# A change to a kernel

A Trainium2 kernel in raw Bass. Each change is traced through the code before it is run; then its result is given, and at the end why.

## The inputs

From the reference program:

~~~python
kernel_name = 'mk_seq_postln_d1_jaxref_r4_5dff55'
~~~

The reference program's inputs, by name, type and shape:

~~~text
L0_attn_x: float32 [4, 1024, 256]
L0_attn_in_proj_w: float32 [768, 256]
L0_attn_in_proj_b: float32 [768]
L0_attn_out_proj_w: float32 [256, 256]
L0_attn_out_proj_b: float32 [256]
L0_ffn_router_weight: float32 [16, 256]
L0_ffn_e_bias: float32 [16]
L0_ffn_gate_w: float32 [16, 128, 256]
L0_ffn_up_w: float32 [16, 128, 256]
L0_ffn_down_w: float32 [16, 256, 128]
L0_ffn_sh_gate_w: float32 [256, 256]
L0_ffn_sh_up_w: float32 [256, 256]
L0_ffn_sh_down_w: float32 [256, 256]
~~~

## The kernel

This version passes the check below. Parts that the changes do not touch are left out, as marked.

~~~python
import concourse.bass as bass
from concourse import mybir
from contextlib import ExitStack
F32 = mybir.dt.float32
F16 = mybir.dt.float16
ALU = mybir.AluOpType
ACT = mybir.ActivationFunctionType
AX = mybir.AxisListType
P = 128
B, S, D = 4, 1024, 256
T = B * S
H, HD = 16, 16
WIN = 64
NE, I, NSH, TOPK = 16, 128, 2, 4
NX = NE + NSH
EPS = 1e-5
CH = 512
NC = T // CH
NT = CH // P
KD = D // P
NH2 = S // CH
WSC = 64.0
BIG = 32768.0
HG = 4
NG = H // HG
NR = B * NG
VW = HG * (HD + 1)
MR = 112
SLOTS = [(qc, kt, max(qc * CH, kt * P - WIN)) for qc in range(NH2) for kt in range(S // P)
         if kt * P - WIN < (qc + 1) * CH]
NSL = len(SLOTS)
# ... lines 32 to 35 left out
        for piece, (lo, hi) in enumerate([(0, min(w, CH)), (CH, w)]):
# ... lines 37 to 40 left out
UNITS = max_units()
NU = len(UNITS)
NEEDS = [0, next(u for u, (t, _, _, hi, _) in enumerate(UNITS) if t * P >= CH or hi > CH)]
SECOND = next(u for u, (t, *_) in enumerate(UNITS) if t * P >= CH)
TAIL = 5
def share(slot):
    cols = [(qc + 1) * CH - q0 for qc, _, q0 in SLOTS]
    lo, hi = (NU * sum(cols[:n]) // sum(cols) for n in (slot, slot + 1))
    return [((n - TAIL) % NU, n >= TAIL) for n in range(lo, hi)]
def settle(eng, sem):
    eng.sem_inc(sem, 1)
def wait(eng, sem, value):
    if not (isinstance(value, int) and value <= 0):
        eng.wait_ge(sem, value)
def rounds(eng, n, body):
    body(0, 0, 0)
    body(1, 1, 0)
    with eng.Fori(1, n // 2 - 1) as i:
        body(i * 2, 0, i)
        body(i * 2 + 1, 1, i)
    body(n - 2, 0, n // 2 - 1)
    body(n - 1, 1, n // 2 - 1, last=True)
def attention_moe(nc, x, xT, winT, bqkT, bvr, woutT, bout, rwT, ebias, gwT, uwT, dwT, sgT, suT, sdT, out):
    with ExitStack() as ctx:
        q_dram = nc.dram_tensor("q_dram", [2, B * D // 2, NH2, 2, CH], F16).ap()
        k_dram = nc.dram_tensor("k_dram", [2, B * D // 2, NH2, 2, CH], F16).ap()
        c_dram = nc.dram_tensor("c_dram", [NE, T], F32).ap()
        banks = [ctx.enter_context(nc.psum_tensor(f"bank{i}", [P, CH], F32)) for i in range(8)]
        def keep(name, shape, dt):
            return ctx.enter_context(nc.sbuf_tensor(name, shape, dt))
        def opener(where, prefix):
            def sb(name, shape, dt):
                return where.enter_context(nc.sbuf_tensor(prefix + name, shape, dt))
            def sems(names):
                return {n: where.enter_context(nc.semaphore(prefix + n)) for n in names.split()}
            return sb, sems
        ident = keep("ident", [P, P], F32)
        o_all = keep("o_all", [P, NH2, NR, NT, HG * HD], F32)
        wh = {"g": keep("gh", [P, KD, NX, I], F16), "u": keep("uh", [P, KD, NX, I], F16), "d": keep("dh", [P, NX, D], F16)}
        wl = {"g": keep("gl", [P, KD, NX, I], F16), "u": keep("ul", [P, KD, NX, I], F16), "d": keep("dl", [P, NX, D], F16)}
        with ExitStack() as att:
            v_all = att.enter_context(nc.sbuf_tensor("v_all", [P, NR, S // P, VW], F32))
            with ExitStack() as st:
                projection(nc, *opener(st, "p_"), banks, ident, v_all, q_dram, k_dram, xT, winT, bqkT, bvr)
            with ExitStack() as st:
                attention(nc, *opener(st, "a_"), banks, ident, v_all, o_all, wh, wl, q_dram, k_dram,
                          gwT, uwT, dwT, sgT, suT, sdT)
        with ExitStack() as st:
            experts(nc, *opener(st, "e_"), banks, ident, o_all, wh, wl, c_dram, x, woutT, bout, rwT, ebias, out)
def projection(nc, sb, sems, banks, ident, v_all, q_dram, k_dram, xT, winT, bqkT, bvr):
    stage = sb("stage", [P, KD, 3 * D], F32)
    winh = sb("winh", [P, KD, 3 * D], F16)
    winl = sb("winl", [P, KD, 3 * D], F16)
    bqk = sb("bqk", [P, 4], F32)
    bqs = sb("bqs", [P, 4], F32)
    bv = sb("bv", [P, NG, HG * HD], F32)
    xf = [sb(f"xf{p}", [P, KD, CH], F32) for p in range(2)]
    xh = [sb(f"xh{p}", [P, KD, CH], F16) for p in range(2)]
    xl = [sb(f"xl{p}", [P, KD, CH], F16) for p in range(2)]
    qkf = [sb(f"qkf{m}", [P, CH], F32) for m in range(4)]
    qk16 = [sb(f"qk16{p}", [P, 2, 4, CH], F16) for p in range(2)]
    s = sems("""w_loaded b_loaded w_hi w_lo bias_done ident_zero ident_done ones_done x_loaded0 x_loaded1 x_hi
        x_split proj_ready qk_f32 qk_hi qk_lo v_done qk_written0 qk_written1 settled""")
    x_loaded = [s["x_loaded0"], s["x_loaded1"]]
    qk_written = [s["qk_written0"], s["qk_written1"]]
    NM = 6
    with nc.Block() as block:
        @block.sync
        def _(sp):
            def load_x(c, p):
                sp.dma_start(xf[p][:], xT[:, bass.ds(c * CH, CH)].rearrange("(k p) t -> p k t", p=P))\
                  .then_inc(x_loaded[p], 16)
            load_x(0, 0)
            for k in range(KD):
                sp.dma_start(stage[:, k, :], winT.rearrange("(k p) n -> p k n", p=P)[:, k]).then_inc(s["w_loaded"], 16)
            sp.dma_start(bqk[:], bqkT).then_inc(s["b_loaded"], 16)
            sp.dma_start(bv[:].rearrange("p g n -> p (g n)"), bvr.partition_broadcast(P)).then_inc(s["b_loaded"], 16)
            load_x(1, 1)
            def body(c, p, k, last=False):
                if not (isinstance(c, int) and c >= NC - 2):
                    sp.wait_ge(s["x_split"], c + 1)
                    load_x(c + 2, p)
                sp.wait_ge(s["qk_lo"], c * 4 + 4)
                settle(sp, s["settled"])
                for part in range(2):
                    for m in range(4):
                        dst = (q_dram, k_dram)[m // 2][part, bass.ds(k * (D // 2) + (m % 2) * HD * HG, HD * HG), p]
                        sp.dma_start(dst, qk16[p][:, part, m, :])\
                          .then_inc(qk_written[p], 16)
            rounds(sp, NC, body)
            for p in range(2):
                sp.wait_ge(qk_written[p], 128 * (NC // 2))
        @block.gpsimd
        def _(pool):
            pool.memset(ident[:], 0.0).then_inc(s["ident_zero"], 1)
            pool.memset(v_all[:, :, :, HG * HD:VW], 1.0).then_inc(s["ones_done"], 1)
            pool.wait_ge(s["ident_zero"], 1)
            pool.affine_select(out=ident[:], in_=ident[:], compare_op=ALU.not_equal, fill=1.0, base=0,
                               pattern=[[-1, P]], channel_multiplier=1).then_inc(s["ident_done"], 1)
            def split_x(c, p):
                pool.wait_ge(s["x_hi"], c + 1)
                settle(pool, s["settled"])
                pool.tensor_tensor(xl[p][:], xf[p][:], xh[p][:], op=ALU.subtract).then_inc(s["x_split"], 1)
            def body(c, p, k, last=False):
                if not last:
                    split_x(c + 1, 1 - p)
                for m in range(4):
                    pool.wait_ge(s["qk_hi"], c * 4 + m + 1)
                    pool.tensor_tensor(qk16[p][:, 1, m, :], qkf[m][:], qk16[p][:, 0, m, :], op=ALU.subtract)\
                        .then_inc(s["qk_lo"], 1)
            split_x(0, 0)
            rounds(pool, NC, body)
        @block.tensor
        def _(pe):
            pe.wait_ge(s["w_lo"], 1)
            def body(c, p, k, last=False):
                pe.wait_ge(s["x_split"], c + 1)
                for m in range(NM):
                    bank = banks[m]
                    if m < 4:
                        wait(pe, s["qk_f32"], c * 4 - 4 + m + 1)
                    else:
                        wait(pe, s["v_done"], c * NT - NT + 2 * (m - 3))
                    for half in range(1 if m < 4 else 2):
                        n = 0
                        for w, xx in ((winh, xh[p]), (winh, xl[p]), (winl, xh[p])):
                            for kk in range(KD):
                                if m < 4:
                                    mm = pe.matmul(bank[:], w[:, kk, m * P:m * P + P], xx[:, kk, :],
                                                   start=(n == 0), stop=(n == 5))
                                else:
                                    lo = (2 * (m - 4) + half) * P
                                    mm = pe.matmul(bank[:, half * D:half * D + D], xx[:, kk, lo:lo + P],
                                                   w[:, kk, 2 * D:3 * D], start=(n == 0), stop=(n == 5))
                                n += 1
                    mm.then_inc(s["proj_ready"], 1)
            rounds(pe, NC, body)
        @block.scalar
        def _(act):
            def hi_x(c, p, k):
                act.wait_ge(x_loaded[p], k * 16 + 16)
                wait(act, s["proj_ready"], (c - 1) * NM)
                act.copy(xh[p][:], xf[p][:]).then_inc(s["x_hi"], 1)
            act.wait_ge(s["w_loaded"], 16 * KD)
            act.mul(winh[:], stage[:], WSC).then_inc(s["w_hi"], 1)
            hi_x(0, 0, 0)
            act.wait_ge(s["b_loaded"], 32)
            act.mul(bqs[:, 0:2], bqk[:, 0:2], HD ** -0.5).then_inc(s["bias_done"], 1)
            act.copy(bqs[:, 2:4], bqk[:, 2:4]).then_inc(s["bias_done"], 1)
            act.wait_ge(s["bias_done"], 2)
            def body(c, p, k, last=False):
                if not last:
                    hi_x(c + 1, 1 - p, k + p)
                for m in range(4):
                    act.wait_ge(s["proj_ready"], c * NM + m + 1)
                    wait(act, s["qk_lo"], c * 4 - 4 + m + 1)
                    scale = (HD ** -0.5 if m < 2 else 1.0) / WSC
                    act.activation(qkf[m][:], banks[m][:], ACT.Identity, bias=bqs[:, m:m + 1], scale=scale)\
                       .then_inc(s["qk_f32"], 1)
            rounds(act, NC, body)
        @block.vector
        def _(dve):
            dve.wait_ge(s["w_hi"], 1)
            dve.scalar_tensor_tensor(winl[:], stage[:], WSC, winh[:], op0=ALU.mult, op1=ALU.subtract)\
               .then_inc(s["w_lo"], 1)
            dve.wait_ge(s["b_loaded"], 32)
            def body(c, p, k, last=False):
                for m in range(4):
                    dve.wait_ge(s["qk_f32"], c * 4 + m + 1)
                    if m == 0:
                        wait(dve, qk_written[p], k * 128)
                    dve.tensor_copy(qk16[p][:, 0, m, :], qkf[m][:]).then_inc(s["qk_hi"], 1)
                for j in range(NT):
                    dve.wait_ge(s["proj_ready"], c * NM + 5 + j // 2)
                    dve.scalar_tensor_tensor(v_all[:, bass.ds(k * NG, NG), p * NT + j, 0:HG * HD],
                                             banks[4 + j // 2][:, (j % 2) * D:(j % 2) * D + D]
                                             .rearrange("p (g n) -> p g n", g=NG), 1.0 / WSC, bv[:],
                                             op0=ALU.mult, op1=ALU.add).then_inc(s["v_done"], 1)
            rounds(dve, NC, body)
def attention(nc, sb, sems, banks, ident, v_all, o_all, wh, wl, q_dram, k_dram, gwT, uwT, dwT, sgT, suT, sdT):
    QS = [sb(f"QS{p}", [P, NH2, HG, CH], F16) for p in range(2)]
    KS = [sb(f"KS{p}", [P, NH2, HG // 2, CH], F16) for p in range(2)]
    VG = [sb(f"VG{p}", [P, S // P, VW], F32) for p in range(2)]
    PT = [[sb(f"PT{p}{h}", [P, CH], F32) for h in range(HG)] for p in range(2)]
# ... lines 225 to 232 left out
    s = sems("""zeroed stack_zero tri_done stack_const otb_zero stacked00 stacked01 stacked10 stacked11 negmax00 negmax01 negmax10 negmax11 v_copied s_ready
# ... lines 234 to 238 left out
    sbank, stbank, otbank, aux = banks[0:3], banks[3:6], banks[6], banks[7]
    NRAW = 2 * KD + 1
    NST = NSL * HG
    LAST_OF = [max(u for u in range(NST) if u % 3 == n) for n in range(3)]
    HALF = [max(i for i, sl in enumerate(SLOTS) if sl[0] == qc) for qc in range(NH2)]
    FIRST = 1 + max(i for i, (qc, kt, _) in enumerate(SLOTS) if qc == 0 or kt < CH // P)
    MAXT, OTT = [FIRST, 1], [HALF[0] + 3, 2]
    def parts(w):
        return (w[:, 0:KD * I].rearrange("p (k i) -> p k i", k=KD),
                w[:, KD * I:2 * KD * I].rearrange("p (k i) -> p k i", k=KD), w[:, 2 * KD * I:])
    def split_of(w, n):
        return (w["g"][:, :, bass.ds(n, 1), :].squeeze(2), w["u"][:, :, bass.ds(n, 1), :].squeeze(2),
                w["d"][:, bass.ds(n, 1), :].squeeze(1))
    with nc.Block() as block:
        @block.sync
        def _(sp):
            def stack(G, p, half):
                for e in range(2):
                    for dst, src, n, both_at, one_at in ((QS[p], q_dram, HG // 2, 0, 2 * HD), (KS[p], k_dram, 0, HD, 0)):
                        a = src[:, bass.ds(G * (2 * HD) + e * HD, HD), half].rearrange("s d i t -> s d (i t)")
                        to = dst[:, half, n * e:n * e + 2, :].rearrange("p i t -> p (i t)")
                        at = 64 * e + both_at
                        sp.dma_start(to[at:at + 2 * HD], a).then_inc(stacked[half][p], 16)
                        at = 64 * e + one_at
                        sp.dma_start(to[at:at + HD], a[0]).then_inc(stacked[half][p], 16)
            def load_raw(n, p):
                wait(sp, s["w_lo"], (n - 1) * 3)
                g, u, d = parts(raw[p])
                if isinstance(n, int) and n < NSH:
                    gs, us = (a.rearrange("(k p) (e i) -> k p e i", p=P, i=I)[:, :, n, :] for a in (sgT, suT))
                    src = sdT.rearrange("(e i) n -> e i n", i=I)[n]
                else:
                    gs, us = (a[:, bass.ds(n - NSH, 1), :].squeeze(1).rearrange("(k p) i -> k p i", p=P)
                              for a in (gwT, uwT))
                    src = dwT[:, bass.ds(n - NSH, 1), :].squeeze(1)
                for kk in range(KD):
                    sp.dma_start(g[:, kk, :], gs[kk]).then_inc(raw_loaded[p], 16)
                    sp.dma_start(u[:, kk, :], us[kk]).then_inc(raw_loaded[p], 16)
                sp.dma_start(d, src).then_inc(raw_loaded[p], 16)
            def put_max(G, p, half):
                sp.wait_ge(s["mT_done"], G * NH2 + half + 1)
                sp.dma_start(QS[p][MR:MR + 1, half, :, :].rearrange("o h t -> o (h t)"), mT[half][:])\
                  .then_inc(negmax[half][p], 16)
            sp.wait_ge(s["stack_const"], 4)
            for G in range(2):
                for half in range(NH2):
                    stack(G, G, half)
            for n in range(NSH):
                load_raw(n, n)
            put_max(0, 0, 0)
            def body(G, p, k, last=False):
                more = not (isinstance(G, int) and G >= NR - 2)
                put_max(G, p, 1)
                load_raw(G + NSH, p)
                if more:
                    sp.wait_ge(s["st_ready"], G * NST + FIRST * HG)
                    stack(G + 2, p, 0)
                if not last:
                    put_max(G + 1, 1 - p, 0)
                if more:
                    sp.wait_ge(s["st_ready"], G * NST + NST)
                    stack(G + 2, p, 1)
            rounds(sp, NR, body)
        @block.gpsimd
        def _(pool):
            pool.memset(idb[:], 0.0).then_inc(s["zeroed"], 1)
            pool.memset(tri[:], 0.0).then_inc(s["zeroed"], 1)
            pool.memset(triT[:], 0.0).then_inc(s["zeroed"], 1)
            pool.wait_ge(s["zeroed"], 3)
            pool.affine_select(out=idb[:], in_=idb[:], compare_op=ALU.not_equal, fill=BIG, base=0,
                               pattern=[[-1, P]], channel_multiplier=1).then_inc(s["tri_done"], 1)
            pool.affine_select(out=tri[:], in_=tri[:], compare_op=ALU.is_ge, fill=-BIG, base=0,
                               pattern=[[-1, P]], channel_multiplier=1).then_inc(s["tri_done"], 1)
            pool.affine_select(out=triT[:], in_=triT[:], compare_op=ALU.is_ge, fill=-BIG, base=0,
                               pattern=[[1, P]], channel_multiplier=-1).then_inc(s["tri_done"], 1)
            def copy_v(G, p):
                wait(pool, s["pv_done"], (G - 1) * NSL)
                settle(pool, s["settled"])
                pool.tensor_copy(VG[p][:], v_all[:, bass.ds(G, 1), :, :].squeeze(1)).then_inc(s["v_copied"], 1)
            def body(G, p, k, last=False):
                if not last:
                    copy_v(G + 1, 1 - p)
            copy_v(0, 0)
            rounds(pool, NR, body)
        @block.tensor
        def _(pe):
            def scores(G, p, k, u):
                t, piece, lo, hi, heads = UNITS[u]
                bank = sbank[u % 3]
                for half in range(NH2):
                    if u == NEEDS[half]:
                        pe.wait_ge(stacked[half][p], k * 128 + 128)
                wait(pe, s["max_done"], G * NU + u - 2)
                for n, h in enumerate(heads):
                    at = n * (hi - lo)
                    m0, m1 = max(lo, P * t + WIN), hi
                    mm = pe.matmul(bank[:, at:at + hi - lo], QS[p][0:MR, t // NT, h, t % NT * P:t % NT * P + P],
                                   KS[p][0:MR, piece, h % 2, 0:hi - lo], start=True, stop=(m1 <= m0))
                    if m1 > m0:
                        mm = pe.matmul(bank[:, at + m0 - lo:at + hi - lo], idb[:],
                                       tri[:, m0 - P * t - WIN:m1 - P * t - WIN], start=False, stop=True)
                mm.then_inc(s["s_ready"], 1)
# ... lines 341 to 384 left out
            pe.wait_ge(s["tri_done"], 3)
            for u in range(NU - TAIL):
                scores(0, 0, 0, u)
            maxT(0, 0)
            pe.wait_ge(s["otb_zero"], 1)
            def body(G, p, k, last=False):
                def some_scores(units):
                    for u, ahead in units:
                        if not ahead:
                            scores(G, p, k, u)
                        elif not last:
                            scores(G + 1, 1 - p, k + p, u)
                for i in range(NSL):
                    rest = share(i)
                    for h in range(HG):
                        scoresT(G, p, k, i, h)
                        some_scores(rest[h:h + 1])
                    some_scores(rest[HG:])
                    if i:
                        weighted(G, p, i - 1)
                    if i == MAXT[1]:
                        maxT(G, 1)
                    if i == OTT[1] and not (isinstance(G, int) and G == 0):
                        outT(G - 1, 1)
                    if i == OTT[0]:
                        outT(G, 0)
                    if i == MAXT[0] and not last:
                        maxT(G + 1, 0)
                weighted(G, p, NSL - 1)
# ... lines 414 to 416 left out
        def _(act):
            def split_hi(n, p, k):
                act.wait_ge(raw_loaded[p], (k + 1) * 16 * NRAW)
                for src, dst in zip(parts(raw[p]), split_of(wh, n)):
                    act.mul(dst, src, WSC).then_inc(s["w_hi"], 1)
            def exp(G, p, i, h):
                qc, kt, q0 = SLOTS[i]
                u = i * HG + h
                act.wait_ge(s["st_ready"], G * NST + u + 1)
                if h == 0:
                    wait(act, s["pv_done"], G * NSL + i - 1)
                w = (qc + 1) * CH - q0
                act.activation(PT[(p + i) % 2][h][:, 0:w], stbank[u % 3][:, 0:w], ACT.Exp).then_inc(s["exp_done"], 1)
            def out_copy(G, qc):
                act.wait_ge(s["pv_done"], G * NSL + HALF[qc] + 1)
                wait(act, s["ott_ready"], G * NH2 + qc)
                act.copy(OTs[:], otbank[:]).then_inc(s["ot_done"], 1)
            def mT_copy(G, p, k, half):
                act.wait_ge(s["mT_ready"], G * NH2 + half + 1)
                if not (isinstance(G, int) and G == 0):
                    act.wait_ge(negmax[half][1 - p], (k + p) * 16)
                act.mul(mT[half][:], aux[0:HG * NT, 0:P], -1.0).then_inc(s["mT_done"], 1)
            for n in range(NSH):
                split_hi(n, n, 0)
            mT_copy(0, 0, 0, 0)
            def body(G, p, k, last=False):
                for i in range(NSL):
                    for h in range(HG):
                        exp(G, p, i, h)
                    if i == 0 and not (isinstance(G, int) and G == 0):
                        out_copy(G - 1, NH2 - 1)
                    if i == HALF[0] + 1:
                        out_copy(G, 0)
                    if i == HALF[0]:
                        split_hi(G + NSH, p, k + 1)
                    if i == MAXT[1]:
                        mT_copy(G, p, k, 1)
                    if i == MAXT[0] and not last:
                        mT_copy(G + 1, 1 - p, k + p, 0)
            rounds(act, NR, body)
            out_copy(NR - 1, NH2 - 1)
        @block.vector
        def _(dve):
            for a in (*QS, *KS):
                last_ = dve.memset(a[:], 0.0)
            last_.then_inc(s["stack_zero"], 1)
            dve.wait_ge(s["stack_zero"], 1)
            for a in KS:
                dve.memset(a[96:P], 1.0).then_inc(s["stack_const"], 2)
            dve.memset(otbank[:], 0.0).then_inc(s["otb_zero"], 1)
            def smax(G, p, u):
                t, piece, lo, hi, heads = UNITS[u]
                n, w = len(heads), hi - lo
                dve.wait_ge(s["s_ready"], G * NU + u + 1)
                if u in (0, SECOND):
                    wait(dve, s["mT_ready"], G * NH2 - 1 + (u == SECOND))
                dve.tensor_reduce(mx[:, piece, t // NT, heads[0]:heads[0] + n, t % NT],
                                  sbank[u % 3][:, 0:n * w].rearrange("p (h k) -> p h k", h=n),
                                  AX.X, ALU.max).then_inc(s["max_done"], 1)
            def both(G, half):
                dve.wait_ge(s["max_done"], G * NU + (NU if half else SECOND))
                a, b = (mx[:, n, half, :, 0 if half else NT - 1:NT] for n in range(2))
                dve.tensor_tensor(a, a, b, op=ALU.max).then_inc(s["both_max"], 1)
# ... lines 480 to 490 left out
            def split_lo(n, p):
                for i, (src, hi_, dst) in enumerate(zip(parts(raw[p]), split_of(wh, n), split_of(wl, n))):
                    dve.wait_ge(s["w_hi"], 3 * n + i + 1)
                    dve.scalar_tensor_tensor(dst, src, WSC, hi_, op0=ALU.mult, op1=ALU.subtract)\
                       .then_inc(s["w_lo"], 1)
            for u in range(NU - TAIL):
                smax(0, 0, u)
            both(0, 0)
            for n in range(NSH):
                split_lo(n, n)
            def body(G, p, k, last=False):
                for i in range(NSL):
                    for u, ahead in share(i):
                        if not ahead:
                            smax(G, p, u)
                        elif not last:
                            smax(G + 1, 1 - p, u)
                    if i == MAXT[1]:
                        both(G, 1)
                    if i == OTT[1] and not (isinstance(G, int) and G == 0):
                        normal(G - 1, 1)
                    if i == OTT[0]:
                        normal(G, 0)
                    if i == MAXT[0] - 1 and not last:
                        both(G + 1, 0)
                    if i == HALF[0] + 1:
                        split_lo(G + NSH, p)
            rounds(dve, NR, body)
            normal(NR - 1, NH2 - 1)
def experts(nc, sb, sems, banks, ident, o_all, wh, wl, c_dram, x, woutT, bout, rwT, ebias, out):
    G, U, Y, X = banks[0:2], banks[2:4], banks[4:6], banks[6:8]
    NCB, NHB = 4, 3
# ... lines 523 to 534 left out
    zz, st, mv, ve, rstd = ([sb(f"{n}{w}", [P, *shape], F32) for w in range(2)] for n, shape in
                            (("z", (NT, D)), ("st", (NT, 6)), ("mv", (NT, 2)), ("ve", (NT,)), ("rstd", (NT,))))
# ... lines 537 to 560 left out
    LAG = 2
# ... lines 562 to 565 left out
    STEPS = {0: "on", 1: "ont", 3: "y", 4: "var", 6: "norm", 7: "x1t", 9: "logits", 10: "route0", 11: "route1",
             12: "route2", 13: "route3", 14: "route4", 16: "cT"}
    with nc.Block() as block:
# ... lines 569 to 574 left out
            def load_x(c):
                wait(sp, s["z_done"], c * 2)
                sp.dma_start(xb[:], x[bass.ds(c * CH, CH), :].rearrange("(j p) n -> p j n", p=P))\
                  .then_inc(s["xb_loaded"], 16)
# ... lines 579 to 588 left out
            def body(t, first=False, last=False):
                for e in range(NE):
                    load_c(t, e)
                    if e == 8 and not first:
                        sp.wait_ge(s["out_ready"], t * NT)
                        sp.dma_start(out[bass.ds((t - 1) * CH, CH), :].rearrange("(j p) n -> p j n", p=P), oo[:])\
                          .then_inc(s["out_written"], 16)
                    if e == 4 and not last:
                        load_x2(t)
                    if e == NE - 1 and not last:
                        store_c(t + 1)
# ... lines 600 to 614 left out
        def _(pool):
            pool.memset(mhalf[:], -0.5).then_inc(s["consts"], 1)
            pool.memset(tri[:], 1.0).then_inc(s["consts"], 1)
            pool.wait_ge(s["consts"], 2)
            pool.affine_select(out=tri[:], in_=tri[:], compare_op=ALU.is_gt, fill=0.0, base=0,
                               pattern=[[1, NE], [-1, NE]], channel_multiplier=0).then_inc(s["consts"], 1)
            pool.wait_ge(s["w_loaded"], 64)
            def add_bo(c):
                pool.wait_ge(s["xb_loaded"], c * 16 + 16)
                for j in range(NT):
                    last_ = pool.tensor_tensor(xb[:, j, :], xb[:, j, :], bo[:], op=ALU.add)
                last_.then_inc(s["xb_done"], 1)
            def rstd_(w, c, var, eps, done):
                pool.wait_ge(var, c * NT + NT)
                settle(pool, s["settled"])
                pool.tensor_scalar(ve[w][:], mv[w][:, :, 1], EPS, None, op0=ALU.add).then_inc(eps, 1)
                pool.wait_ge(eps, c + 1)
                pool.tensor_tensor(rstd[w][:], ve[w][:], mhalf[:], op=ALU.pow).then_inc(done, 1)
            def first_norm(c):
                rstd_(0, c, s["var_done"], s["eps_done"], s["rstd_done"])
                pool.wait_ge(s["x1_done"], c * NT + NT)
                settle(pool, s["settled"])
                pool.tensor_copy(kept(c), tiles(x1c)).then_inc(s["x1_kept"], 1)
            def second_norm(t):
                rstd_(1, t, s["var2_done"], s["eps2_done"], s["rstd2_done"])
            add_bo(0)
            first_norm(0)
            add_bo(1)
            first_norm(1)
            with pool.Fori(2, NC) as c:
                add_bo(c)
                second_norm(c - 2)
                first_norm(c)
            second_norm(NC - 2)
            second_norm(NC - 1)
        @block.tensor
        def _(pe):
# ... lines 652 to 688 left out
            def up(t, n):
                N = t * NX + n
# ... lines 691 to 714 left out
            def body(t, first=False, last=False):
                for n in range(NX):
                    up(t, n)
                    if n >= LAG:
                        down(t, n - LAG)
                    elif not first:
                        down(t - 1, NX - LAG + n)
                    if n in STEPS and not last:
                        step(t + 1, STEPS[n])
# ... lines 724 to 730 left out
        def _(act):
# ... lines 732 to 757 left out
            def silu(t, n):
                N = t * NX + n
# ... lines 760 to 762 left out
            def high(t, n):
                N = t * NX + n
# ... lines 765 to 769 left out
            def body(t, last=False):
                for n in range(NX):
                    silu(t, n)
                    high(t, n)
                    if n in STEPS and not last:
                        step(t + 1, STEPS[n])
# ... lines 776 to 780 left out
        def _(dve):
# ... lines 782 to 818 left out
            FROM = [0, 7, 13, 20, 22, 30]
# ... lines 820 to 871 left out
            def gated(t, n):
                N = t * NX + n
# ... lines 874 to 884 left out
            def low(t, n):
                N = t * NX + n
# ... lines 887 to 908 left out
            def body(t, first=False, last=False):
                for n in range(NX):
                    if not first:
                        finish(t - 1, n)
                    gated(t, n)
                    low(t, n)
                    if n in STEPS and not last:
                        step(t + 1, STEPS[n])
# ... lines 917 to 924 left out
def kernel(**inputs):
# ... lines 926 to 954 left out
    for name, a in list(arrays.items()):
        a = np.ascontiguousarray(a)
        arrays[name] = a
        ins[name] = nc.dram_tensor(name, a.shape, mybir.dt.from_np(a.dtype), kind="ExternalInput").ap()
    out = nc.dram_tensor("out", (T, D), F32, kind="ExternalOutput").ap()
# ... lines 960 to 963 left out
~~~

## The check

Each version is built for the chip and then run in the instruction-level simulator with its race detector on. The run must end, and the outputs must be finite and agree with the reference within bounds. A version can fail by a data race, a semaphore race, a deadlock, NaN or inf, wrong values, a read of memory that it has not written, or a refusal by the build. The simulator fills memory that was never written with NaN and refuses most reads of bytes that still belong to an earlier tile. The race detector takes semaphore waits and drains, with what follows from them, as order. Queue order serves between TensorE's matmuls and transposes, except in the row-tile case below; on another engine it does not order a compute instruction's write after an earlier compute instruction's read, whatever the distance. It also counts as data races, when nothing orders them, two engines on one PSUM bank and 32-partition quadrant, reads included; two matmuls from different row tiles of one tiling mode into one bank and quadrant; and two Pool instructions in which different Q7 cores both read or both write the same 16 partitions, the cores being counted from each operand's start partition. A wait on an engine's compute instruction covers its earlier compute instructions. Most reads of SBUF or PSUM bytes last written under another tensor's name are refused, padding included.

## Change 1, to the kernel above

~~~diff
--- before.py
+++ after.py
@@ -75,153 +75,22 @@
                 return {n: where.enter_context(nc.semaphore(prefix + n)) for n in names.split()}
             return sb, sems
         ident = keep("ident", [P, P], F32)
-        o_all = keep("o_all", [P, NH2, NR, NT, HG * HD], F32)
         wh = {"g": keep("gh", [P, KD, NX, I], F16), "u": keep("uh", [P, KD, NX, I], F16), "d": keep("dh", [P, NX, D], F16)}
         wl = {"g": keep("gl", [P, KD, NX, I], F16), "u": keep("ul", [P, KD, NX, I], F16), "d": keep("dl", [P, NX, D], F16)}
-        with ExitStack() as att:
-            v_all = att.enter_context(nc.sbuf_tensor("v_all", [P, NR, S // P, VW], F32))
-            with ExitStack() as st:
-                projection(nc, *opener(st, "p_"), banks, ident, v_all, q_dram, k_dram, xT, winT, bqkT, bvr)
-            with ExitStack() as st:
-                attention(nc, *opener(st, "a_"), banks, ident, v_all, o_all, wh, wl, q_dram, k_dram,
-                          gwT, uwT, dwT, sgT, suT, sdT)
+        with ExitStack() as st:
+            o_all = attention(nc, st, banks, ident, wh, wl, q_dram, k_dram, xT, winT, bqkT, bvr,
+                              gwT, uwT, dwT, sgT, suT, sdT)
         with ExitStack() as st:
             experts(nc, *opener(st, "e_"), banks, ident, o_all, wh, wl, c_dram, x, woutT, bout, rwT, ebias, out)
-def projection(nc, sb, sems, banks, ident, v_all, q_dram, k_dram, xT, winT, bqkT, bvr):
-    stage = sb("stage", [P, KD, 3 * D], F32)
-    winh = sb("winh", [P, KD, 3 * D], F16)
-    winl = sb("winl", [P, KD, 3 * D], F16)
-    bqk = sb("bqk", [P, 4], F32)
-    bqs = sb("bqs", [P, 4], F32)
-    bv = sb("bv", [P, NG, HG * HD], F32)
-    xf = [sb(f"xf{p}", [P, KD, CH], F32) for p in range(2)]
-    xh = [sb(f"xh{p}", [P, KD, CH], F16) for p in range(2)]
-    xl = [sb(f"xl{p}", [P, KD, CH], F16) for p in range(2)]
-    qkf = [sb(f"qkf{m}", [P, CH], F32) for m in range(4)]
-    qk16 = [sb(f"qk16{p}", [P, 2, 4, CH], F16) for p in range(2)]
-    s = sems("""w_loaded b_loaded w_hi w_lo bias_done ident_zero ident_done ones_done x_loaded0 x_loaded1 x_hi
-        x_split proj_ready qk_f32 qk_hi qk_lo v_done qk_written0 qk_written1 settled""")
-    x_loaded = [s["x_loaded0"], s["x_loaded1"]]
-    qk_written = [s["qk_written0"], s["qk_written1"]]
-    NM = 6
-    with nc.Block() as block:
-        @block.sync
-        def _(sp):
-            def load_x(c, p):
-                sp.dma_start(xf[p][:], xT[:, bass.ds(c * CH, CH)].rearrange("(k p) t -> p k t", p=P))\
-                  .then_inc(x_loaded[p], 16)
-            load_x(0, 0)
-            for k in range(KD):
-                sp.dma_start(stage[:, k, :], winT.rearrange("(k p) n -> p k n", p=P)[:, k]).then_inc(s["w_loaded"], 16)
-            sp.dma_start(bqk[:], bqkT).then_inc(s["b_loaded"], 16)
-            sp.dma_start(bv[:].rearrange("p g n -> p (g n)"), bvr.partition_broadcast(P)).then_inc(s["b_loaded"], 16)
-            load_x(1, 1)
-            def body(c, p, k, last=False):
-                if not (isinstance(c, int) and c >= NC - 2):
-                    sp.wait_ge(s["x_split"], c + 1)
-                    load_x(c + 2, p)
-                sp.wait_ge(s["qk_lo"], c * 4 + 4)
-                settle(sp, s["settled"])
-                for part in range(2):
-                    for m in range(4):
-                        dst = (q_dram, k_dram)[m // 2][part, bass.ds(k * (D // 2) + (m % 2) * HD * HG, HD * HG), p]
-                        sp.dma_start(dst, qk16[p][:, part, m, :])\
-                          .then_inc(qk_written[p], 16)
-            rounds(sp, NC, body)
-            for p in range(2):
-                sp.wait_ge(qk_written[p], 128 * (NC // 2))
-        @block.gpsimd
-        def _(pool):
-            pool.memset(ident[:], 0.0).then_inc(s["ident_zero"], 1)
-            pool.memset(v_all[:, :, :, HG * HD:VW], 1.0).then_inc(s["ones_done"], 1)
-            pool.wait_ge(s["ident_zero"], 1)
-            pool.affine_select(out=ident[:], in_=ident[:], compare_op=ALU.not_equal, fill=1.0, base=0,
-                               pattern=[[-1, P]], channel_multiplier=1).then_inc(s["ident_done"], 1)
-            def split_x(c, p):
-                pool.wait_ge(s["x_hi"], c + 1)
-                settle(pool, s["settled"])
-                pool.tensor_tensor(xl[p][:], xf[p][:], xh[p][:], op=ALU.subtract).then_inc(s["x_split"], 1)
-            def body(c, p, k, last=False):
-                if not last:
-                    split_x(c + 1, 1 - p)
-                for m in range(4):
-                    pool.wait_ge(s["qk_hi"], c * 4 + m + 1)
-                    pool.tensor_tensor(qk16[p][:, 1, m, :], qkf[m][:], qk16[p][:, 0, m, :], op=ALU.subtract)\
-                        .then_inc(s["qk_lo"], 1)
-            split_x(0, 0)
-            rounds(pool, NC, body)
-        @block.tensor
-        def _(pe):
-            pe.wait_ge(s["w_lo"], 1)
-            def body(c, p, k, last=False):
-                pe.wait_ge(s["x_split"], c + 1)
-                for m in range(NM):
-                    bank = banks[m]
-                    if m < 4:
-                        wait(pe, s["qk_f32"], c * 4 - 4 + m + 1)
-                    else:
-                        wait(pe, s["v_done"], c * NT - NT + 2 * (m - 3))
-                    for half in range(1 if m < 4 else 2):
-                        n = 0
-                        for w, xx in ((winh, xh[p]), (winh, xl[p]), (winl, xh[p])):
-                            for kk in range(KD):
-                                if m < 4:
-                                    mm = pe.matmul(bank[:], w[:, kk, m * P:m * P + P], xx[:, kk, :],
-                                                   start=(n == 0), stop=(n == 5))
-                                else:
-                                    lo = (2 * (m - 4) + half) * P
-                                    mm = pe.matmul(bank[:, half * D:half * D + D], xx[:, kk, lo:lo + P],
-                                                   w[:, kk, 2 * D:3 * D], start=(n == 0), stop=(n == 5))
-                                n += 1
-                    mm.then_inc(s["proj_ready"], 1)
-            rounds(pe, NC, body)
-        @block.scalar
-        def _(act):
-            def hi_x(c, p, k):
-                act.wait_ge(x_loaded[p], k * 16 + 16)
-                wait(act, s["proj_ready"], (c - 1) * NM)
-                act.copy(xh[p][:], xf[p][:]).then_inc(s["x_hi"], 1)
-            act.wait_ge(s["w_loaded"], 16 * KD)
-            act.mul(winh[:], stage[:], WSC).then_inc(s["w_hi"], 1)
-            hi_x(0, 0, 0)
-            act.wait_ge(s["b_loaded"], 32)
-            act.mul(bqs[:, 0:2], bqk[:, 0:2], HD ** -0.5).then_inc(s["bias_done"], 1)
-            act.copy(bqs[:, 2:4], bqk[:, 2:4]).then_inc(s["bias_done"], 1)
-            act.wait_ge(s["bias_done"], 2)
-            def body(c, p, k, last=False):
-                if not last:
-                    hi_x(c + 1, 1 - p, k + p)
-                for m in range(4):
-                    act.wait_ge(s["proj_ready"], c * NM + m + 1)
-                    wait(act, s["qk_lo"], c * 4 - 4 + m + 1)
-                    scale = (HD ** -0.5 if m < 2 else 1.0) / WSC
-                    act.activation(qkf[m][:], banks[m][:], ACT.Identity, bias=bqs[:, m:m + 1], scale=scale)\
-                       .then_inc(s["qk_f32"], 1)
-            rounds(act, NC, body)
-        @block.vector
-        def _(dve):
-            dve.wait_ge(s["w_hi"], 1)
-            dve.scalar_tensor_tensor(winl[:], stage[:], WSC, winh[:], op0=ALU.mult, op1=ALU.subtract)\
-               .then_inc(s["w_lo"], 1)
-            dve.wait_ge(s["b_loaded"], 32)
-            def body(c, p, k, last=False):
-                for m in range(4):
-                    dve.wait_ge(s["qk_f32"], c * 4 + m + 1)
-                    if m == 0:
-                        wait(dve, qk_written[p], k * 128)
-                    dve.tensor_copy(qk16[p][:, 0, m, :], qkf[m][:]).then_inc(s["qk_hi"], 1)
-                for j in range(NT):
-                    dve.wait_ge(s["proj_ready"], c * NM + 5 + j // 2)
-                    dve.scalar_tensor_tensor(v_all[:, bass.ds(k * NG, NG), p * NT + j, 0:HG * HD],
-                                             banks[4 + j // 2][:, (j % 2) * D:(j % 2) * D + D]
-                                             .rearrange("p (g n) -> p g n", g=NG), 1.0 / WSC, bv[:],
-                                             op0=ALU.mult, op1=ALU.add).then_inc(s["v_done"], 1)
-            rounds(dve, NC, body)
-def attention(nc, sb, sems, banks, ident, v_all, o_all, wh, wl, q_dram, k_dram, gwT, uwT, dwT, sgT, suT, sdT):
+def attention(nc, ctx, banks, ident, wh, wl, q_dram, k_dram, xT, winT, bqkT, bvr, gwT, uwT, dwT, sgT, suT, sdT):
+    def sb(name, shape, dt, where=ctx):
+        return where.enter_context(nc.sbuf_tensor(name, shape, dt))
+    def sems(names):
+        return {n: ctx.enter_context(nc.semaphore("a_" + n)) for n in names.split()}
+    v_all = sb("v_all", [P, NR, S // P, VW], F32)
     QS = [sb(f"QS{p}", [P, NH2, HG, CH], F16) for p in range(2)]
     KS = [sb(f"KS{p}", [P, NH2, HG // 2, CH], F16) for p in range(2)]
     VG = [sb(f"VG{p}", [P, S // P, VW], F32) for p in range(2)]
-    PT = [[sb(f"PT{p}{h}", [P, CH], F32) for h in range(HG)] for p in range(2)]
     idb = sb("idb", [P, P], F16)
     tri = sb("tri", [P, P], F16)
     triT = sb("triT", [P, P], F16)
@@ -230,12 +99,34 @@
     OTs = sb("OTs", [P, CH], F32)
     rec = sb("rec", [P, NT, HG], F32)
     raw = [sb(f"raw{p}", [P, 2 * KD * I + D], F32) for p in range(2)]
+    with ExitStack() as pj:
+        stage = sb("stage", [P, KD, 3 * D], F32, pj)
+        winh = sb("winh", [P, KD, 3 * D], F16, pj)
+        winl = sb("winl", [P, KD, 3 * D], F16, pj)
+        bqk = sb("bqk", [P, 4], F32, pj)
+        bqs = sb("bqs", [P, 4], F32, pj)
+        bv = sb("bv", [P, NG, HG * HD], F32, pj)
+        xf = [sb(f"xf{p}", [P, KD, CH], F32, pj) for p in range(2)]
+        xh = [sb(f"xh{p}", [P, KD, CH], F16, pj) for p in range(2)]
+        xl = [sb(f"xl{p}", [P, KD, CH], F16, pj) for p in range(2)]
+        qkf = [sb(f"qkf{m}", [P, CH], F32, pj) for m in range(4)]
+        qk16 = [sb(f"qk16{p}", [P, 2, 4, CH], F16, pj) for p in range(2)]
+    o_all = sb("o_all", [P, NH2, NR, NT, HG * HD], F32)
+    PT = [[sb(f"PT{p}{h}", [P, CH], F32) for h in range(HG)] for p in range(2)]
+    j = sems("""w_loaded b_loaded w_hi w_lo bias_done ident_zero ident_done ones_done x_loaded0 x_loaded1 x_hi
+        x_split proj_ready qk_f32 qk_hi qk_lo v_done qk_written0 qk_written1 """)
+    x_loaded = [j["x_loaded0"], j["x_loaded1"]]
+    qk_written = [j["qk_written0"], j["qk_written1"]]
     s = sems("""zeroed stack_zero tri_done stack_const otb_zero stacked00 stacked01 stacked10 stacked11 negmax00 negmax01 negmax10 negmax11 v_copied s_ready
         max_done both_max mT_ready mT_done st_ready exp_done pv_done ot_done ott_ready rec_done o_done
         raw_loaded0 raw_loaded1 w_hi w_lo settled""")
     stacked = [[s[f"stacked{half}{p}"] for p in range(2)] for half in range(NH2)]
     negmax = [[s[f"negmax{half}{p}"] for p in range(2)] for half in range(NH2)]
     raw_loaded = [s["raw_loaded0"], s["raw_loaded1"]]
+    NM = 6
+    pbank = [banks[3 + m % 2] for m in range(4)] + banks[5:7]
+    FIRST_S = [[range(*((NU - TAIL) * (n * NM + m + d) // (2 * NM) for d in range(2))) for m in range(NM)]
+               for n in range(2)]
     sbank, stbank, otbank, aux = banks[0:3], banks[3:6], banks[6], banks[7]
     NRAW = 2 * KD + 1
     NST = NSL * HG
@@ -243,6 +134,8 @@
     HALF = [max(i for i, sl in enumerate(SLOTS) if sl[0] == qc) for qc in range(NH2)]
     FIRST = 1 + max(i for i, (qc, kt, _) in enumerate(SLOTS) if qc == 0 or kt < CH // P)
     MAXT, OTT = [FIRST, 1], [HALF[0] + 3, 2]
+    def first_scores(c, m):
+        return FIRST_S[c - NC + 2][m] if isinstance(c, int) and c >= NC - 2 else ()
     def parts(w):
         return (w[:, 0:KD * I].rearrange("p (k i) -> p k i", k=KD),
                 w[:, KD * I:2 * KD * I].rearrange("p (k i) -> p k i", k=KD), w[:, 2 * KD * I:])
@@ -252,6 +145,26 @@
     with nc.Block() as block:
         @block.sync
         def _(sp):
+            def load_x(c, p):
+                sp.dma_start(xf[p][:], xT[:, bass.ds(c * CH, CH)].rearrange("(k p) t -> p k t", p=P))\
+                  .then_inc(x_loaded[p], 16)
+            load_x(0, 0)
+            for k in range(KD):
+                sp.dma_start(stage[:, k, :], winT.rearrange("(k p) n -> p k n", p=P)[:, k]).then_inc(j["w_loaded"], 16)
+            sp.dma_start(bqk[:], bqkT).then_inc(j["b_loaded"], 16)
+            sp.dma_start(bv[:].rearrange("p g n -> p (g n)"), bvr.partition_broadcast(P)).then_inc(j["b_loaded"], 16)
+            load_x(1, 1)
+            def project(c, p, k, last=False):
+                if not (isinstance(c, int) and c >= NC - 2):
+                    sp.wait_ge(j["x_split"], c + 1)
+                    load_x(c + 2, p)
+                sp.wait_ge(j["qk_lo"], c * 4 + 4)
+                settle(sp, s["settled"])
+                for part in range(2):
+                    for m in range(4):
+                        dst = (q_dram, k_dram)[m // 2][part, bass.ds(k * (D // 2) + (m % 2) * HD * HG, HD * HG), p]
+                        sp.dma_start(dst, qk16[p][:, part, m, :])\
+                          .then_inc(qk_written[p], 16)
             def stack(G, p, half):
                 for e in range(2):
                     for dst, src, n, both_at, one_at in ((QS[p], q_dram, HG // 2, 0, 2 * HD), (KS[p], k_dram, 0, HD, 0)):
@@ -279,10 +192,22 @@
                 sp.wait_ge(s["mT_done"], G * NH2 + half + 1)
                 sp.dma_start(QS[p][MR:MR + 1, half, :, :].rearrange("o h t -> o (h t)"), mT[half][:])\
                   .then_inc(negmax[half][p], 16)
+            project(0, 0, 0)
+            project(1, 1, 0)
+            for p in range(2):
+                sp.wait_ge(qk_written[p], 128)
             sp.wait_ge(s["stack_const"], 4)
-            for G in range(2):
-                for half in range(NH2):
-                    stack(G, G, half)
+            stack(0, 0, 0)
+            with sp.Fori(1, NC // 2 - 1) as i:
+                project(i * 2, 0, i)
+                project(i * 2 + 1, 1, i)
+            stack(0, 0, 1)
+            project(NC - 2, 0, NC // 2 - 1)
+            project(NC - 1, 1, NC // 2 - 1, last=True)
+            for p in range(2):
+                sp.wait_ge(qk_written[p], 128 * (NC // 2))
+            for half in range(NH2):
+                stack(1, 1, half)
             for n in range(NSH):
                 load_raw(n, n)
             put_max(0, 0, 0)
@@ -311,6 +236,32 @@
                                pattern=[[-1, P]], channel_multiplier=1).then_inc(s["tri_done"], 1)
             pool.affine_select(out=triT[:], in_=triT[:], compare_op=ALU.is_ge, fill=-BIG, base=0,
                                pattern=[[1, P]], channel_multiplier=-1).then_inc(s["tri_done"], 1)
+            pool.memset(ident[:], 0.0).then_inc(j["ident_zero"], 1)
+            pool.memset(v_all[:, :, :, HG * HD:VW], 1.0).then_inc(j["ones_done"], 1)
+            pool.wait_ge(j["ident_zero"], 1)
+            pool.affine_select(out=ident[:], in_=ident[:], compare_op=ALU.not_equal, fill=1.0, base=0,
+                               pattern=[[-1, P]], channel_multiplier=1).then_inc(j["ident_done"], 1)
+            for a in (QS[1], KS[1]):
+                pool.memset(a[:], 0.0).then_inc(s["stack_zero"], 1)
+            def split_x(c, p):
+                pool.wait_ge(j["x_hi"], c + 1)
+                settle(pool, s["settled"])
+                pool.tensor_tensor(xl[p][:], xf[p][:], xh[p][:], op=ALU.subtract).then_inc(j["x_split"], 1)
+            def project(c, p, k, last=False):
+                if not last:
+                    split_x(c + 1, 1 - p)
+                for m in range(4):
+                    pool.wait_ge(j["qk_hi"], c * 4 + m + 1)
+                    pool.tensor_tensor(qk16[p][:, 1, m, :], qkf[m][:], qk16[p][:, 0, m, :], op=ALU.subtract)\
+                        .then_inc(j["qk_lo"], 1)
+            split_x(0, 0)
+            project(0, 0, 0)
+            project(1, 1, 0)
+            with pool.Fori(1, NC // 2 - 1) as i:
+                project(i * 2, 0, i)
+                project(i * 2 + 1, 1, i)
+            project(NC - 2, 0, NC // 2 - 1)
+            project(NC - 1, 1, NC // 2 - 1, last=True)
             def copy_v(G, p):
                 wait(pool, s["pv_done"], (G - 1) * NSL)
                 settle(pool, s["settled"])
@@ -382,9 +333,40 @@
                 for j in range(NT):
                     mm = pe.transpose(aux[:, j * P:j * P + P], OTs[:, j * P:j * P + P], ident[:])
                 mm.then_inc(s["ott_ready"], 1)
+            def project(c, p, k, last=False):
+                pe.wait_ge(j["x_split"], c + 1)
+                for m in range(NM):
+                    bank = pbank[m]
+                    if m < 4:
+                        wait(pe, j["qk_f32"], c * 4 + m - 1)
+                    else:
+                        wait(pe, j["v_done"], c * NT - NT + 2 * (m - 3))
+                    for half in range(1 if m < 4 else 2):
+                        n = 0
+                        for w, xx in ((winh, xh[p]), (winh, xl[p]), (winl, xh[p])):
+                            for kk in range(KD):
+                                if m < 4:
+                                    mm = pe.matmul(bank[:], w[:, kk, m * P:m * P + P], xx[:, kk, :],
+                                                   start=(n == 0), stop=(n == 5))
+                                else:
+                                    lo = (2 * (m - 4) + half) * P
+                                    mm = pe.matmul(bank[:, half * D:half * D + D], xx[:, kk, lo:lo + P],
+                                                   w[:, kk, 2 * D:3 * D], start=(n == 0), stop=(n == 5))
+                                n += 1
+                    mm.then_inc(j["proj_ready"], 1)
+                    for u in first_scores(c, m):
+                        scores(0, 0, 0, u)
+            pe.wait_ge(j["w_lo"], 1)
             pe.wait_ge(s["tri_done"], 3)
-            for u in range(NU - TAIL):
-                scores(0, 0, 0, u)
+            project(0, 0, 0)
+            project(1, 1, 0)
+            with pe.Fori(1, NC // 2 - 1) as i:
+                project(i * 2, 0, i)
+                project(i * 2 + 1, 1, i)
+            project(NC - 2, 0, NC // 2 - 1)
+            project(NC - 1, 1, NC // 2 - 1, last=True)
+            pe.wait_ge(j["qk_f32"], NC * 4)
+            pe.wait_ge(j["v_done"], NC * NT)
             maxT(0, 0)
             pe.wait_ge(s["otb_zero"], 1)
             def body(G, p, k, last=False):
@@ -415,6 +397,33 @@
             outT(NR - 1, 1)
         @block.scalar
         def _(act):
+            def hi_x(c, p, k):
+                act.wait_ge(x_loaded[p], k * 16 + 16)
+                wait(act, j["proj_ready"], (c - 1) * NM)
+                act.copy(xh[p][:], xf[p][:]).then_inc(j["x_hi"], 1)
+            act.wait_ge(j["w_loaded"], 16 * KD)
+            act.mul(winh[:], stage[:], WSC).then_inc(j["w_hi"], 1)
+            hi_x(0, 0, 0)
+            act.wait_ge(j["b_loaded"], 32)
+            act.mul(bqs[:, 0:2], bqk[:, 0:2], HD ** -0.5).then_inc(j["bias_done"], 1)
+            act.copy(bqs[:, 2:4], bqk[:, 2:4]).then_inc(j["bias_done"], 1)
+            act.wait_ge(j["bias_done"], 2)
+            def project(c, p, k, last=False):
+                if not last:
+                    hi_x(c + 1, 1 - p, k + p)
+                for m in range(4):
+                    act.wait_ge(j["proj_ready"], c * NM + m + 1)
+                    wait(act, j["qk_lo"], c * 4 - 4 + m + 1)
+                    scale = (HD ** -0.5 if m < 2 else 1.0) / WSC
+                    act.activation(qkf[m][:], pbank[m][:], ACT.Identity, bias=bqs[:, m:m + 1], scale=scale)\
+                       .then_inc(j["qk_f32"], 1)
+            project(0, 0, 0)
+            project(1, 1, 0)
+            with act.Fori(1, NC // 2 - 1) as i:
+                project(i * 2, 0, i)
+                project(i * 2 + 1, 1, i)
+            project(NC - 2, 0, NC // 2 - 1)
+            project(NC - 1, 1, NC // 2 - 1, last=True)
             def split_hi(n, p, k):
                 act.wait_ge(raw_loaded[p], (k + 1) * 16 * NRAW)
                 for src, dst in zip(parts(raw[p]), split_of(wh, n)):
@@ -457,13 +466,15 @@
             out_copy(NR - 1, NH2 - 1)
         @block.vector
         def _(dve):
-            for a in (*QS, *KS):
-                last_ = dve.memset(a[:], 0.0)
-            last_.then_inc(s["stack_zero"], 1)
-            dve.wait_ge(s["stack_zero"], 1)
+            for a in (QS[0], KS[0]):
+                dve.memset(a[:], 0.0).then_inc(s["stack_zero"], 1)
+            dve.wait_ge(j["w_hi"], 1)
+            dve.scalar_tensor_tensor(winl[:], stage[:], WSC, winh[:], op0=ALU.mult, op1=ALU.subtract)\
+               .then_inc(j["w_lo"], 1)
+            dve.wait_ge(j["b_loaded"], 32)
+            dve.wait_ge(s["stack_zero"], 4)
             for a in KS:
                 dve.memset(a[96:P], 1.0).then_inc(s["stack_const"], 2)
-            dve.memset(otbank[:], 0.0).then_inc(s["otb_zero"], 1)
             def smax(G, p, u):
                 t, piece, lo, hi, heads = UNITS[u]
                 n, w = len(heads), hi - lo
@@ -493,8 +504,30 @@
                     dve.wait_ge(s["w_hi"], 3 * n + i + 1)
                     dve.scalar_tensor_tensor(dst, src, WSC, hi_, op0=ALU.mult, op1=ALU.subtract)\
                        .then_inc(s["w_lo"], 1)
-            for u in range(NU - TAIL):
-                smax(0, 0, u)
+            def project(c, p, k, last=False):
+                for m in range(NM):
+                    if m < 4:
+                        dve.wait_ge(j["qk_f32"], c * 4 + m + 1)
+                        if m == 0:
+                            wait(dve, qk_written[p], k * 128)
+                        dve.tensor_copy(qk16[p][:, 0, m, :], qkf[m][:]).then_inc(j["qk_hi"], 1)
+                    else:
+                        dve.wait_ge(j["proj_ready"], c * NM + m + 1)
+                        for n in range(2):
+                            dve.scalar_tensor_tensor(v_all[:, bass.ds(k * NG, NG), p * NT + 2 * (m - 4) + n, 0:HG * HD],
+                                                     pbank[m][:, n * D:n * D + D].rearrange("p (g n) -> p g n", g=NG),
+                                                     1.0 / WSC, bv[:], op0=ALU.mult, op1=ALU.add)\
+                               .then_inc(j["v_done"], 1)
+                    for u in first_scores(c, m):
+                        smax(0, 0, u)
+            project(0, 0, 0)
+            project(1, 1, 0)
+            with dve.Fori(1, NC // 2 - 1) as i:
+                project(i * 2, 0, i)
+                project(i * 2 + 1, 1, i)
+            project(NC - 2, 0, NC // 2 - 1)
+            project(NC - 1, 1, NC // 2 - 1, last=True)
+            dve.memset(otbank[:], 0.0).then_inc(s["otb_zero"], 1)
             both(0, 0)
             for n in range(NSH):
                 split_lo(n, n)
@@ -517,6 +550,7 @@
                         split_lo(G + NSH, p)
             rounds(dve, NR, body)
             normal(NR - 1, NH2 - 1)
+    return o_all
 def experts(nc, sb, sems, banks, ident, o_all, wh, wl, c_dram, x, woutT, bout, rwT, ebias, out):
     G, U, Y, X = banks[0:2], banks[2:4], banks[4:6], banks[6:8]
     NCB, NHB = 4, 3
~~~

### Trace

1. The hunks in order.
- Top level: `o_all` and `v_all` are no longer kept outside. `attention` gets one stack `st` and returns `o_all`.
- `projection` is removed as a separate Block.
- Allocations: the `pj` stack holds stage through qk16 and closes. Then `o_all` and `PT` are allocated. Semaphore sets `j` and `s` exist, with `pbank` = banks 3,4,3,4,5,6, and `FIRST_S`.
- SP: project, stack and qk_written waits are interleaved.
- Pool: ident, ones, the QS[1]/KS[1] memsets and project are added before `copy_v`.
- PE: project plus early scores.
- ACT: hi_x and project.
- DVE: stack_zero split, project plus early smax, and the otbank memset moved later.
- `return o_all`.

2. Space, in bytes per partition.
- ident 512 + wh/wl 55296 = 55808.
- v_all 34816, QS 16384, KS 8192, VG 4352, idb/tri/triT 768, OTs 2048, rec 64, raw 6144. The two unprinted buffers mx and mT are about 1280. This reaches about 129856.
- pj: stage 6144, winh and winl 6144, biases 32, bv 1024, xf 8192, xh 4096, xl 4096, qkf 8192, qk16 16384 = 54304. The peak is about 184160.
- o_all 32768 + PT 16384 = 49152, which lies over the pj bytes.
- The usable size is about 208 KiB (212992), so the peak fits.

3. Projection banks. Bank 3 serves m=0 and m=2. `wait(pe, j["qk_f32"], c * 4 + m - 1)`: at c=1, m=0 it asks for 3, which is ACT's m=2 of chunk 0, the last reader of bank 3. m=1 asks for 4, and m=2 asks for 5 (m=0 of this chunk). At c=7, m=3 it asks for 30, which is chunk 7's m=1. For v, m=4 at c=1 waits for v_done 2 and m=5 for 4, and DVE increments twice per bank. Scores use banks 0 to 2. Banks 3 to 6 change hands after `pe.wait_ge(j["qk_f32"], NC * 4)` and the v_done wait for 32.

4. Can the early scores deadlock? For t=0..7 the key widths are 192, 320, 448, 576, 704, 832, 960 and 1024. The unit builder is partly unprinted; packing heads into 512 columns gives about 2+4+4+5+6+8+8+8 = 45, so NU-TAIL is 40. Chunk 6 takes units 0 to 19, and chunk 7 takes 20 to 39. scores(0) needs stacked[0][0] at 128: eight DMAs of 16, issued after chunks 0 and 1 were written. Half 1 is stacked before SP enters project(6), so nothing there depends on PE's chunk 6. PE scores u waits max_done u-2, and DVE reaches smax(u-3) after qk_f32 for a matmul already issued. No cycle forms.

5. Zeroing. DVE increments stack_zero twice and Pool twice, and `dve.wait_ge(s["stack_zero"], 4)` needs all four. The ones in KS[96:P] follow, each adding 2, and SP waits for 4. Both QS memsets are covered, Pool's through DVE's wait.

6. Does DVE's `memset(otbank)` race with its own last read of bank 6? Queue order does not cover that write after read. Chunk 7, m=5 has units 36 to 39. scores(39) waits max_done 37, given by smax(36), which stands behind the v reads. smax(39) waits on s_ready 40. The round trip through PE orders the memset, given the count of step 4.

7. Removed Block barrier and v_all. `copy_v(0, 0)` has no pv_done wait and none on v_done. Rows 0 to 3 are written by DVE in chunks 0 and 1. Pool has waited for qk_hi of chunk 7, a later DVE instruction, which covers them. copy_v(1) also reads a row below 4. Later ones wait for pv_done, which PE reaches only after v_done 32. The ones memset is Pool's own, and the chain x_split, proj_ready, qk_f32, qk_hi returns to Pool. `ident` is covered for PE by x_split.

8. DRAM rows. G=0 reads rows 0 to 31, which k=0 writes. `sp.wait_ge(qk_written[p], 128)` stands before any chunk 2 store. stack(1) comes after both reach 512. The rows written in the Fori start at 128, disjoint from group 0.

9. Aliases inside attention. PT covers qkf and qk16 bytes. ACT's exp waits for st_ready. scoresT is left out, so its negmax wait is unseen. If it waits for the maximum row that it presumably reads, SP's put_max follows `qk_written` 512 and the DMA reads of qk16 are over. o_all's writer is `normal`, also left out. It comes after OTs has been produced and transposed, behind PE's last read of xh and DVE's last read of bv.

10. The name `j` is now a dict, and `for j in range(NT)` in outT is local to that function. DVE's project uses `n` instead, so no printed lookup is shadowed.

11. Lifetime of o_all. `def sb(name, shape, dt, where=ctx)` puts o_all in ctx, and the caller passes `st`. The line `with ExitStack() as st: o_all = attention(...)` closes st before `experts(nc, *opener(st, "e_"), banks, ident, o_all, ...)`. The space at 129856 to 162624 is therefore free when experts allocates, beginning at 55808. o_all stays intact only if experts needs no more than 129856 - 55808 = 74048 bytes.

12. How large is experts? Its allocation list is mostly left out.
- Printed or implied: zz 8192, xb, oo and x1c at 4096 each, kept copies up to 8192, and NCB=4 broadcasts of [P, CH] F32, 8192.
- Plausible besides: three hidden buffers with their high and low parts 12288, silu results 4096, x1 transposed in F32 and in F16 halves 12288, o transposed in halves 4096, wout stage and halves 4096, a routing comparison 4096, and c, biases and small scratch about 6000.
- These sum to about 84000, above 74048, though the unprinted sizes leave this unsettled. The earlier layout kept o_all outside and allowed experts up to 124416.

13. Consequence if it reaches. In o_all, half 0 of batch 0 is the first 4096 bytes, and half 0 of batch 1 the next, so a small overlap hits chunks 0 and 1. Chunk 0 is read in the prologue before dependent buffers are filled. Chunk 1's values would later be overwritten under an `e_` name before their read, and that read is refused. An unordered writer would instead be a race.

14. Weighing. The queues, banks and counts close. The riskiest access is experts' read of o_all after its stack has closed. No printed line keeps those bytes, and the size estimate leans towards overlap. The forecast is a refused read of bytes owned by another tensor, with a pass remaining possible if experts ends below 74048 bytes.

Verdict before the run: it reads memory that it has not written, or goes out of bounds (chance of passing: 46 in 100).

### Result

The version was refused by the build.

~~~text
AssertionError: semaphore name "a_w_hi" already allocated
  line 994, in kernel: attention_moe(nc, **ins, out=out)
  line 81, in attention_moe: o_all = attention(nc, st, banks, ident, wh, wl, q_dram, k_dram, xT, winT, bqkT, bvr,
  line 120, in attention: s = sems("""zeroed stack_zero tri_done stack_const otb_zero stacked00 stacked01 stacked10 stacked11 negmax00 negmax01 negmax10 negmax11 v_copied s_ready
  line 89, in sems: return {n: ctx.enter_context(nc.semaphore("a_" + n)) for n in names.split()}
~~~

## Trying a fix

The build stops at line 120, while the set `s` is made, because the semaphore name "a_w_hi" is already allocated. The change lets one helper name every semaphore `"a_" + n` and calls it twice on one open stack. The call for `j` lists `w_hi w_lo`, so it takes "a_w_hi" and "a_w_lo". The call for `s` lists the same two names at its end. Before, the sets had the prefixes "p_" and "a_" and lived in separate stacks. Comparing the printed lists shows only these two names in both; "a_w_lo" would be refused next. The dictionaries `j` and `s` already keep the uses apart, so only the allocated names must differ. Giving the set `j` its former prefix "p_" cures both collisions and leaves every wait and increment alone.

~~~diff
--- before.py
+++ after.py
@@ -86,6 +86,6 @@
     def sb(name, shape, dt, where=ctx):
         return where.enter_context(nc.sbuf_tensor(name, shape, dt))
-    def sems(names):
-        return {n: ctx.enter_context(nc.semaphore("a_" + n)) for n in names.split()}
+    def sems(names, prefix="a_"):
+        return {n: ctx.enter_context(nc.semaphore(prefix + n)) for n in names.split()}
     v_all = sb("v_all", [P, NR, S // P, VW], F32)
     QS = [sb(f"QS{p}", [P, NH2, HG, CH], F16) for p in range(2)]
@@ -115,5 +115,5 @@
     PT = [[sb(f"PT{p}{h}", [P, CH], F32) for h in range(HG)] for p in range(2)]
     j = sems("""w_loaded b_loaded w_hi w_lo bias_done ident_zero ident_done ones_done x_loaded0 x_loaded1 x_hi
-        x_split proj_ready qk_f32 qk_hi qk_lo v_done qk_written0 qk_written1 """)
+        x_split proj_ready qk_f32 qk_hi qk_lo v_done qk_written0 qk_written1 """, "p_")
     x_loaded = [j["x_loaded0"], j["x_loaded1"]]
     qk_written = [j["qk_written0"], j["qk_written1"]]
~~~

The projection's semaphores become "p_w_hi" and "p_w_lo", distinct from those of `s`, and no count changes. Both sets together stay far below 256. What remains is the risk that the refusal hid: `o_all` is read by `experts` after `st` has closed, and it survives only if the expert buffers end within 74048 bytes. Their sizes are mostly left out, so a refused read of `o_all` is about as likely as a pass. Chance of passing: 48 in 100.

The patched version failed with a data race.

~~~text
RaceCondition: Single-core race (core 0)
WRITE(e_sg0) without proper synchronization with prior op WRITE(o_all) which is Pool instruction #82, but this WRITE is only synchronized with Pool instructions through #81.
Prior Instruction I-6535 :  PL TensorCopy out=[dt.float32@o_all_set:[[8192, 128], [1, 1024]]] in=[dt.float32@e_x1c_set:[[1024, 128], [64, 4], [256, 4], [1, 64]]]  update:S[e_x1_kept]++1
Current Instruction I-8413 : ACT Activation wait:S[e_g_ready]>=1 out=[dt.float32@e_sg0_set:[[512, 128], [1, 512]]] in=[dt.float32@bank0_set:[[512, 128], [1, 512]], 0, 0.015625, 0] func=ActivationFunctionType.Silu  update:S[e_silu_done]++1
~~~

### A second try, on top of the first

The first fault is gone: the names build, and a fault that the refusal hid now shows, the one step 11 of the trace pointed at. Instruction #82 is Pool's `tensor_copy(kept(c), tiles(x1c))`, writing `o_all`. ACT's Silu writes `e_sg0`, ordered only through #81. Change 1 allocates `o_all` in `st`, which closes before `experts`, so `e_sg0` gets its bytes while `experts` still uses `o_all` for the kept rows. No wait can cure that; `o_all` must outlive the call. Outside both stacks it adds 32768 to the peak of 184160, giving 216928, above the usable size of about 208 KiB. `OTs`, `rec` and `raw` (8256) can lie over `pj` bytes with `PT` if `raw` takes exactly the bytes of `stage`, since each is then first written after the projection's reads of the bytes it takes: 208672.

~~~diff
--- before.py
+++ after.py
@@ -76,12 +76,14 @@
             return sb, sems
         ident = keep("ident", [P, P], F32)
+        o_all = keep("o_all", [P, NH2, NR, NT, HG * HD], F32)
         wh = {"g": keep("gh", [P, KD, NX, I], F16), "u": keep("uh", [P, KD, NX, I], F16), "d": keep("dh", [P, NX, D], F16)}
         wl = {"g": keep("gl", [P, KD, NX, I], F16), "u": keep("ul", [P, KD, NX, I], F16), "d": keep("dl", [P, NX, D], F16)}
         with ExitStack() as st:
-            o_all = attention(nc, st, banks, ident, wh, wl, q_dram, k_dram, xT, winT, bqkT, bvr,
-                              gwT, uwT, dwT, sgT, suT, sdT)
+            attention(nc, st, banks, ident, o_all, wh, wl, q_dram, k_dram, xT, winT, bqkT, bvr,
+                      gwT, uwT, dwT, sgT, suT, sdT)
         with ExitStack() as st:
             experts(nc, *opener(st, "e_"), banks, ident, o_all, wh, wl, c_dram, x, woutT, bout, rwT, ebias, out)
-def attention(nc, ctx, banks, ident, wh, wl, q_dram, k_dram, xT, winT, bqkT, bvr, gwT, uwT, dwT, sgT, suT, sdT):
+def attention(nc, ctx, banks, ident, o_all, wh, wl, q_dram, k_dram, xT, winT, bqkT, bvr,
+              gwT, uwT, dwT, sgT, suT, sdT):
     def sb(name, shape, dt, where=ctx):
         return where.enter_context(nc.sbuf_tensor(name, shape, dt))
@@ -97,7 +99,4 @@
     mx = sb("mx", [P, 2, NH2, HG, NT], F32)
     mT = [sb(f"mT{half}", [HG * NT, P], F16) for half in range(NH2)]
-    OTs = sb("OTs", [P, CH], F32)
-    rec = sb("rec", [P, NT, HG], F32)
-    raw = [sb(f"raw{p}", [P, 2 * KD * I + D], F32) for p in range(2)]
     with ExitStack() as pj:
         stage = sb("stage", [P, KD, 3 * D], F32, pj)
@@ -112,5 +111,7 @@
         qkf = [sb(f"qkf{m}", [P, CH], F32, pj) for m in range(4)]
         qk16 = [sb(f"qk16{p}", [P, 2, 4, CH], F16, pj) for p in range(2)]
-    o_all = sb("o_all", [P, NH2, NR, NT, HG * HD], F32)
+    raw = [sb(f"raw{p}", [P, 2 * KD * I + D], F32) for p in range(2)]
+    OTs = sb("OTs", [P, CH], F32)
+    rec = sb("rec", [P, NT, HG], F32)
     PT = [[sb(f"PT{p}{h}", [P, CH], F32) for h in range(HG)] for p in range(2)]
     j = sems("""w_loaded b_loaded w_hi w_lo bias_done ident_zero ident_done ones_done x_loaded0 x_loaded1 x_hi
@@ -551,5 +552,4 @@
             rounds(dve, NR, body)
             normal(NR - 1, NH2 - 1)
-    return o_all
 def experts(nc, sb, sems, banks, ident, o_all, wh, wl, c_dram, x, woutT, bout, rwT, ebias, out):
     G, U, Y, X = banks[0:2], banks[2:4], banks[4:6], banks[6:8]
~~~

`o_all` now has bytes of its own in both phases, so `experts` gets its earlier layout back. `raw` covers exactly `stage`, and its loads follow SP's last `qk_lo` wait, behind both reads of `stage`. `PT`, `OTs` and `rec` are written behind TensorE's final projection waits. The peak of about 208672 leaves some 4100 bytes below about 212,800. The risks are the unprinted sizes and a hidden ordering fault in attention, though the last run got past attention. Chance of passing: 84 in 100.

The patched version passed the check.

The run confirms the whole patch; it was not run on a chip, and no hunk was tested alone. It cures both faults: the two sets have distinct names, and `o_all` keeps its bytes until `experts` ends. It gives up letting `o_all` share the `pj` bytes; `raw`, `OTs` and `rec` share them with `PT` instead. That `rec` is first written late was presumed, as `normal` is left out. The later reads of the kept rows are left out too, so the claim that no wait can cure the overlap is inferred. The tries took over a size that is 512 bytes too high: by their printed shapes `mx` and `mT` take 768 bytes, not about 1280. The bound on `experts` in the first try is therefore 73536. In the second, the peak before is 183648, the sum with `o_all` is 216416 and still too large, and the patched peak is about 208160, which leaves some 4600 bytes.

## Why change 1 failed

A semaphore name stays taken until the stack that allocated it closes. Before the change, `opener(st, "p_")` and `opener(st, "a_")` gave the phases different prefixes, and the projection's stack closed before attention opened.

The second fault also turns on when a stack closes. Bytes from a closed stack may be handed to the next allocation, so a tensor that a later phase uses must come from a stack that stays open until its last use there, unless whatever takes its bytes is written only behind that use. `keep` had given `o_all` that lifetime.

On a chip. The build refuses this version, so no program exists and nothing reaches a chip.

The trace in hindsight. Step 1 recorded only "Semaphore sets `j` and `s` exist" and never expanded the names. That statement is false: the call that should make `s` stops at `w_hi`, so the set never comes to exist. Step 10 came closest: it asked whether the Python name `j` is shadowed, but not whether the two lists hold distinct semaphore names.

Step 11 is right that `st` closes before `experts` uses `o_all`. The overlap that steps 12 and 13 only estimated is real: the first try's run shows `e_sg0` written over bytes of `o_all`. It came out as the race that step 13 named as the other outcome, against Pool's copy into the kept rows, and not as the refused read that step 14 and the verdict forecast. In the version as changed, the build stopped before either could occur.

One size in step 2 is false: the shapes of `mx` and `mT`, which the second try prints, take 256 and 512 bytes, 768 together and not about 1280. The sums 129856 and 184160, and with them the addresses in step 11 and the 74048 of steps 11, 12 and 14, are each 512 too high; the peak fits all the same. Step 12 also counts kept copies among the buffers of `experts`, but the race message shows Pool's kept copy written into `o_all`.

To carry over. When two phases with their own name prefixes are merged under one helper and one open stack, expand every semaphore name with its prefix and look for repeats before tracing any counts. Then check that each tensor a later phase uses comes from a stack that is still open there, or that whatever takes its bytes is written only behind its last use.
